# A change to a kernel

A Trainium2 kernel in Tile. Each change is traced through the code before it is run; then its result is given, and at the end why.

## The reference

~~~python
import numpy as np
import jax
import jax.numpy as jnp
def _softmax(x, axis=-1):
    return jax.nn.softmax(x, axis=axis)
def _gelu(x):
    return jax.nn.gelu(x, approximate=True)
def _silu(x):
    return jax.nn.silu(x)
def _sigmoid(x):
    return jax.nn.sigmoid(x)
def _layernorm(x, axis=-1, eps=1e-5):
    m = jnp.mean(x, axis=axis, keepdims=True)
    v = jnp.var(x, axis=axis, keepdims=True)
    return (x - m) / jnp.sqrt(v + eps)
def _scatter_add(tgt, idx, src, axis=0):
    return tgt.at[idx].add(src)
def _segment_sum(src, seg, n):
    return jax.ops.segment_sum(src, seg, n)
kernel_name = 'mk_adj_resnorm_d2_adj_256_4917a7'
def setup_inputs(seed: int = 0):
    np.random.seed(seed)
    _w = jnp.asarray
    def _rec_inputs():
        import jax
        import jax.numpy as jnp
        _gk = jax.random.key(seed)
        x = -0.0002928 + 1 * jax.random.normal(jax.random.fold_in(_gk, 1), (8, 2048, 256), jnp.float32)
        _a = jax.random.bernoulli(jax.random.fold_in(_gk, 2), 0.00390625, (2048, 2048))
        _a = jnp.logical_or(_a, jnp.swapaxes(_a, -1, -2))
        _a = jnp.logical_or(_a, jnp.eye(2048, dtype=bool))
        adj = _a.astype(jnp.int32)
        return x, adj
    x, adj = _rec_inputs()
    def _L0_gnn_setup():
        import jax, jax.numpy as jnp
        import numpy as np
        ALPHA = 0.2
        NEG_INF = -1000000000000.0
        key = jax.random.key(seed)
        k1, k2, k3, k4, k5 = jax.random.split(key, 5)
        B, N, C_in, C_out = (8, 2048, 256, 256)
        inp = jax.random.normal(k1, (B, N, C_in), dtype=jnp.float32)
        adj = jax.random.randint(k2, (N, N), 0, 2, dtype=jnp.int32)
        limit = 1.414 * np.sqrt(6.0 / (C_in + C_out))
        W1 = jax.random.uniform(k3, (C_in, C_out), jnp.float32, -limit, limit)
        W2 = jax.random.uniform(k4, (C_in, C_out), jnp.float32, -limit, limit)
        W3 = jax.random.uniform(k5, (C_in, C_out), jnp.float32, -limit, limit)
        return {'inp': inp, 'adj': adj, 'W1': W1, 'W2': W2, 'W3': W3}
    _L0_gnn_all = _L0_gnn_setup()
    _L0_gnn_in = {k: v for k, v in _L0_gnn_all.items() if k in ('W1', 'W2', 'W3', )}
    del _L0_gnn_all
    def _L1_gnn_setup():
        import jax, jax.numpy as jnp
        import numpy as np
        IN_DIM = 256
        OUT_DIM = 64
        NUM_HEADS = 4
        ALPHA = 0.2
        NEG_INF = -9000000000000000.0
        key = jax.random.key(seed)
        k1, k2, k3, k4 = jax.random.split(key, 4)
        B, N = (4, 2048)
        h = jax.random.normal(k1, (B, N, IN_DIM), dtype=jnp.float32)
        adj = jax.random.randint(k2, (N, N), 0, 2, dtype=jnp.int32)
        W = jax.random.normal(k3, (IN_DIM, NUM_HEADS * OUT_DIM), dtype=jnp.float32) * (1.0 / np.sqrt(IN_DIM))
        a = jax.random.normal(k4, (2 * OUT_DIM,), dtype=jnp.float32) * (1.0 / np.sqrt(2 * OUT_DIM))
        return {'h': h, 'adj': adj, 'W': W, 'a': a}
    _L1_gnn_all = _L1_gnn_setup()
    _L1_gnn_in = {k: v for k, v in _L1_gnn_all.items() if k in ('W', 'a', )}
    del _L1_gnn_all
    return {
        "x": x,
        "adj": adj,
        "L0_gnn_W1": _L0_gnn_in["W1"],
        "L0_gnn_W2": _L0_gnn_in["W2"],
        "L0_gnn_W3": _L0_gnn_in["W3"],
        "L1_gnn_W": _L1_gnn_in["W"],
        "L1_gnn_a": _L1_gnn_in["a"],
    }
def reference(x, adj, L0_gnn_W1, L0_gnn_W2, L0_gnn_W3, L1_gnn_W, L1_gnn_a):
    import jax
    import jax.numpy as jnp
    def _L0_gnn_ref(inp, adj, W1, W2, W3):
        import jax, jax.numpy as jnp
        import numpy as np
        ALPHA = 0.2
        NEG_INF = -1000000000000.0
        h1 = jnp.einsum('bnc,cd->bnd', inp, W1)
        h2 = jnp.einsum('bnc,cd->bnd', inp, W2)
        h3 = jnp.einsum('bnc,cd->bnd', inp, W3)
        e = jnp.einsum('bnd,bmd->bnm', h1, h2)
        e = jax.nn.leaky_relu(e, ALPHA)
        e = jnp.where(adj[None, :, :] > 0, e, NEG_INF)
        attention = jax.nn.softmax(e, axis=-1)
        h_prime = jnp.einsum('bnm,bmd->bnd', attention, h3)
        return jax.nn.relu(h_prime)
    def _L1_gnn_ref(h, adj, W, a):
        import jax, jax.numpy as jnp
        import numpy as np
        IN_DIM = 256
        OUT_DIM = 64
        NUM_HEADS = 4
        ALPHA = 0.2
        NEG_INF = -9000000000000000.0
        B, N, _ = h.shape
        H, D = (NUM_HEADS, OUT_DIM)
        q = (h @ W).reshape(B, N, H, D)
        a_src, a_dst = (a[:D], a[D:])
        e_src = jnp.einsum('bnhd,d->bnh', q, a_src)
        e_dst = jnp.einsum('bnhd,d->bnh', q, a_dst)
        e = e_src[:, :, None, :] + e_dst[:, None, :, :]
        e = jnp.where(e >= 0, e, ALPHA * e)
        mask = (adj > 0)[None, :, :, None]
        e = jnp.where(mask, e, NEG_INF)
        attn = jax.nn.softmax(e, axis=2)
        h_prime = jnp.einsum('bijh,bjhd->bihd', attn, q)
        return jax.nn.elu(h_prime.reshape(B, N, H * D))
    x = _layernorm(x + _L0_gnn_ref(x, adj, L0_gnn_W1, L0_gnn_W2, L0_gnn_W3), axis=-1)
    x = _layernorm(x + _L1_gnn_ref(x, adj, L1_gnn_W, L1_gnn_a), axis=-1)
    return x
_drawn_inputs = setup_inputs
def setup_inputs(seed=0):
    import zlib
    import numpy as np
    out = dict(_drawn_inputs(seed))
    spreads = {}
    factors = {}
    for name, (base, spread) in spreads.items():
        noise = np.random.default_rng([zlib.crc32(name.encode()), seed]).standard_normal(out[name].shape)
        drawn = base * np.exp(spread * noise) if base else spread * noise
        out[name] = jnp.asarray(drawn.astype(out[name].dtype))
    for name, factor in factors.items():
        out[name] = (out[name] * factor).astype(out[name].dtype)
    return out
~~~

## The kernel

This version passes the check below.

~~~python
from collections import deque
from contextlib import ExitStack
import concourse.bass as bass
import concourse.tile as tile
from concourse import mybir
from concourse.bass import ts
from concourse.masks import make_identity
from concourse._compat import with_exitstack
F32 = mybir.dt.float32
BF16 = mybir.dt.bfloat16
I32 = mybir.dt.int32
I16 = mybir.dt.int16
I8 = mybir.dt.int8
AF = mybir.ActivationFunctionType
ALU = mybir.AluOpType
AX = mybir.AxisListType
PSUM = bass.MemoryType.PSUM
AT = bass.IndirectOffsetOnAxis
P = 128
ALPHA = 0.2
EPS = 1e-5
H = 4
D = 64
MASKED = -127.0
DOWN = 2.0**-60
UP = 2.0**60
LOWEST = -3.0e38
SLOTS = (38, 24, 23, 21, 20, 19, 19, 18, 17, 17, 16, 15, 15, 14, 13, 12)
CHUNK = 2
RING = 16
LEAD = 5
class Weights:
    def __init__(self, nc, const, tmp, ps_tile, w1, w2, w3, wq, a, C, tag):
        KC = C // P
        self.ident = const.tile([P, P], F32, tag="ident", name=f"{tag}ident")
        make_identity(nc, self.ident)
        self.mhalf = const.tile([P, 1], F32, tag="mhalf", name=f"{tag}mhalf")
        nc.gpsimd.memset(self.mhalf, -0.5)
        self.w3 = const.tile([P, KC, C], F32, tag="w3", name=f"{tag}w3_sb")
        self.wqs = const.tile([P, KC, C + 2 * H], F32, tag="wqs", name=f"{tag}wqs")
        self.A = const.tile([P, KC, C], F32, tag="A", name=f"{tag}A")
        a_bc = const.tile([P, 2 * D], F32, tag="a_bc", name=f"{tag}a_bc")
        w12 = tmp.tile([P, 2, KC, C], F32, tag="t", name=f"{tag}w12")
        wT = tmp.tile([P, 2, KC, C], F32, tag="t", name=f"{tag}wT")
        for t, src in ((w12[:, 0], w1), (w12[:, 1], w2), (self.w3, w3)):
            nc.scalar.dma_start(t, src.rearrange("(k p) d -> p k d", p=P))
        nc.scalar.dma_start(self.wqs[:, :, :C], wq.rearrange("(k p) d -> p k d", p=P))
        nc.scalar.dma_start(a_bc, a.rearrange("(o d) -> o d", o=1).to_broadcast([P, 2 * D]))
        for i in range(2):
            pt = ps_tile(f"{tag}ps_w{i}")
            ptv = pt[:, : KC * C].rearrange("p (k d) -> p k d", k=KC)
            for kd in range(KC):
                for kc in range(KC):
                    nc.tensor.transpose(
                        ptv[:, kd, ts(kc, P)], w12[:, i, kc, ts(kd, P)], self.ident
                    )
            nc.vector.tensor_copy(wT[:, i], ptv)
        pa = ps_tile(f"{tag}ps_A")
        for kc in range(KC):
            for kd in range(KC):
                nc.tensor.matmul(
                    pa[:, ts(kc, C)],
                    lhsT=wT[:, 0, kd, ts(kc, P)],
                    rhs=wT[:, 1, kd, :],
                    start=(kd == 0),
                    stop=(kd == KC - 1),
                )
        nc.vector.tensor_copy(self.A, pa[:, : KC * C].rearrange("p (k d) -> p k d", k=KC))
        for k in range(KC):
            for j in range(2):
                prod = tmp.tile([P, H, D], F32, tag="t", name=f"{tag}wa_{k}_{j}")
                nc.vector.tensor_tensor(
                    prod,
                    self.wqs[:, k, :C].rearrange("p (h d) -> p h d", h=H),
                    a_bc[:, ts(j, D)].unsqueeze(1).to_broadcast([P, H, D]),
                    ALU.mult,
                )
                nc.vector.tensor_reduce(
                    self.wqs[:, k, C + j * H : C + (j + 1) * H], prod, AX.X, ALU.add
                )
    def rows_of(self, nc, const, j, C):
        self.wd = const.tile([P, C // P, P], F32, tag="wd", name="wd")
        nc.gpsimd.memset(self.wd, 0.0)
        for k in range(C // P):
            nc.vector.tensor_copy(
                self.wd[:, k, :].rearrange("p (h r) -> p h r", h=H)[:, :, 0],
                self.wqs[:, k, C + j * H : C + (j + 1) * H],
            )
@with_exitstack
def fast_path(
    ctx: ExitStack,
    tc: tile.TileContext,
    x: bass.AP,
    adj: bass.AP,
    w1: bass.AP,
    w2: bass.AP,
    w3: bass.AP,
    wq: bass.AP,
    a: bass.AP,
    out: bass.AP,
    flag: bass.AP,
):
    nc = tc.nc
    B, N, C = x.shape
    NT = N // P
    KC = C // P
    HB = B // 2
    HC = HB * C
    HG = HB * H
    HW = HC // 2
    QW = HW + HG // 2
    offs = [sum(SLOTS[:t]) for t in range(NT)]
    total = sum(SLOTS)
    const = ctx.enter_context(tc.tile_pool(name="const", bufs=1))
    ring = ctx.enter_context(tc.tile_pool(name="ring", bufs=RING))
    xop = ctx.enter_context(tc.tile_pool(name="xown", bufs=2))
    xrp = ctx.enter_context(tc.tile_pool(name="xres", bufs=4))
    gp = ctx.enter_context(tc.tile_pool(name="g", bufs=2))
    wp = ctx.enter_context(tc.tile_pool(name="wide", bufs=4))
    hsp = ctx.enter_context(tc.tile_pool(name="hs", bufs=2))
    ep = ctx.enter_context(tc.tile_pool(name="e", bufs=3))
    sp = ctx.enter_context(tc.tile_pool(name="small", bufs=4))
    ps = ctx.enter_context(tc.tile_pool(name="ps", bufs=4, space=PSUM))
    psa = ctx.enter_context(tc.tile_pool(name="psa", bufs=4, space=PSUM))
    def ps_tile(name):
        return ps.tile([P, 512], F32, tag="ps", name=name)
    def acc_tile(name):
        return psa.tile([P, 512], F32, tag="acc", name=name)
    def ring_tile(name):
        return ring.tile([P, CHUNK * 2 * QW], F32, tag="ring", name=name)
    def wide_tile(name):
        return wp.tile([P, 2 * QW], F32, tag="t", name=name)
    def gather(dst, table, index):
        nc.gpsimd.indirect_dma_start(
            out=dst, out_offset=None, in_=table, in_offset=AT(ap=index, axis=0)
        )
    def scatter(group, table, index, src):
        nc.gpsimd.engine_nop()
        ins = nc.gpsimd.indirect_dma_start(
            out=table, out_offset=AT(ap=index, axis=0), in_=src, in_offset=None
        )
        tc.declare_no_dep(ins.ins, group=group, reason="no row is written twice")
        tc.add_to_no_dep_group(group, ins.ins)
    xg = [tc.dram_tile([N, HC], F32, name=f"xg_{h}") for h in range(2)]
    edges = tc.dram_tile([N, N], F32, name="edges")
    x1s = [tc.dram_tile([N, HC], F32, name=f"x1s_{h}") for h in range(2)]
    qg = [tc.dram_tile([N, 2 * QW], F32, name=f"qg_{h}") for h in range(2)]
    own_d = [tc.dram_tile([N, HG], F32, name=f"own_{h}") for h in range(2)]
    meta_d = tc.dram_tile([N, 64], I32, name="meta_d")
    w = Weights(nc, const, wp, ps_tile, w1, w2, w3, wq, a, C, "")
    ident = w.ident
    adjs = []
    for it in range(NT):
        r = ring_tile(f"adj_{it}")[:, :N]
        nc.sync.dma_start(r.bitcast(I32), adj[ts(it, P), :])
        adjs.append(r)
    count = wp.tile([P, N], I16, tag="t", name="count")
    nc.gpsimd.iota(count, pattern=[[1, N]], base=1, channel_multiplier=0)
    ids = const.tile([P, NT], F32, tag="ids", name="ids")
    nc.gpsimd.iota(
        ids, pattern=[[P, NT]], base=0, channel_multiplier=1, allow_small_or_imprecise_dtypes=True
    )
    meta = hsp.tile([P, NT, 64], I32, tag="hs", name="meta")
    nc.gpsimd.memset(meta, 0)
    cap = const.tile([P, NT], F32, tag="cap", name="cap")
    for t in range(NT):
        nc.gpsimd.memset(cap[:, t : t + 1], float(SLOTS[t]))
    ones = const.tile([P, P], F32, tag="ones", name="ones")
    nc.gpsimd.memset(ones, 1.0)
    deg = const.tile([P, NT], F32, tag="deg", name="deg")
    junk = hsp.tile([P, N], BF16, tag="hs", name="junk")
    for it in range(NT):
        v = adjs[it]
        nc.vector.scalar_tensor_tensor(v, v.bitcast(I32), 0.0, count, ALU.is_gt, ALU.mult)
        nc.scalar.activation(junk, v, AF.Sign, accum_out=deg[:, it : it + 1])
        nc.sync.dma_start(edges[ts(it, P), :], v)
    for b in range(HB):
        nc.sync.dma_start(xg[0][:, ts(b, C)], x[b])
    key = const.tile([P, NT], F32, tag="key", name="key")
    nc.vector.scalar_tensor_tensor(key, deg, float(N), ids, ALU.mult, ALU.subtract)
    nkey = const.tile([P, NT], F32, tag="nkey", name="nkey")
    nc.vector.tensor_scalar_mul(nkey, key, -1.0)
    spread = ring_tile("spread")[:, :N]
    keys = ring_tile("keys")[:, :N]
    for c in range(NT // 4):
        nc.vector.tensor_tensor(
            spread[:, ts(c, 512)].rearrange("p (t n) -> p t n", t=4),
            ident.unsqueeze(1).to_broadcast([P, 4, P]),
            key[:, ts(c, 4)].unsqueeze(2).to_broadcast([P, 4, P]),
            ALU.mult,
        )
        pk = ps_tile(f"ps_key_{c}")
        nc.tensor.matmul(pk, lhsT=ones, rhs=spread[:, ts(c, 512)], start=True, stop=True)
        nc.scalar.copy(keys[:, ts(c, 512)], pk)
    rank = const.tile([P, NT], F32, tag="rank", name="rank")
    ranki = const.tile([P, NT], I32, tag="ranki", name="ranki")
    sign = const.tile([P, NT // 2], F32, tag="sign", name="sign")
    nc.vector.tensor_copy(meta[:, :, 0], ids)
    nc.vector.tensor_copy(meta[:, :, 1], deg)
    junk1 = ring_tile("junk1")[:, :N]
    for it in range(NT):
        if it % 2 == 0:
            nc.vector.tensor_scalar(
                junk1, keys, key[:, it : it + 1], 0.0, ALU.is_gt, ALU.add,
                accum_out=rank[:, it : it + 1],
            )
            continue
        i = it // 2
        nc.scalar.activation(
            junk, keys, AF.Sign, bias=nkey[:, it : it + 1], accum_out=sign[:, i : i + 1]
        )
        nc.vector.tensor_scalar(
            rank[:, it : it + 1], sign[:, i : i + 1], 0.5, 0.5 * (N - 1), ALU.mult, ALU.add
        )
        nc.vector.tensor_copy(ranki[:, it - 1 : it + 1], rank[:, it - 1 : it + 1])
        for j in (it - 1, it):
            scatter("meta", meta_d[:, :], ranki[:, j : j + 1], meta[:, j, :])
    metas = wp.tile([P, NT, 64], I32, tag="t", name="metas")
    nc.sync.dma_start(metas, meta_d.rearrange("(t p) n -> p t n", p=P))
    order = const.tile([P, NT], I32, tag="order", name="order")
    nc.vector.tensor_copy(order, metas[:, :, 0])
    degs = const.tile([P, NT], F32, tag="degs", name="degs")
    nc.vector.tensor_copy(degs, metas[:, :, 1])
    orderR = const.tile([P, NT, 2], I32, tag="orderR", name="orderR")
    orderP = const.tile([P, NT, 2], I32, tag="orderP", name="orderP")
    oidx = const.tile([P, 2, 2, NT, 2], I32, tag="oidx", name="oidx")
    cofs = const.tile([P, 1], F32, tag="cofs", name="cofs")
    idx = const.tile([P, total], I32, tag="idx", name="idx")
    idx2 = const.tile([P, 2, SLOTS[0]], I32, tag="idx2", name="idx2")
    neg = const.tile([P, total], F32, tag="neg", name="neg")
    high = const.tile([P, 1], F32, tag="high", name="high")
    nc.vector.tensor_scalar(high, ids[:, 0:1], 63.5, None, ALU.is_gt)
    nc.vector.tensor_scalar_mul(cofs, high, 2.0 * N)
    meta_r = meta_d.rearrange("(t r p) n -> p t r n", r=2, p=64)
    for c in range(2):
        nc.sync.dma_start(orderR[64 * c : 64 * c + 64], meta_r[:, :, :, 0])
    nc.vector.tensor_scalar(orderP, orderR, 2.0, high, ALU.mult, ALU.add)
    def checks():
        worst = wide_tile("worst")[:, :P]
        nc.gpsimd.memset(worst, 0.0)
        bad = const.tile([P, 2 * NT], F32, tag="bad", name="bad")
        nc.vector.tensor_tensor(bad[:, :NT], degs, cap, ALU.is_gt)
        nc.vector.tensor_scalar(bad[:, NT:], degs, 0.5, None, ALU.is_lt)
        nc.vector.tensor_reduce(worst[:, 0:1], bad, AX.X, ALU.max)
        yield
        pb = ps_tile("ps_bad")
        nc.tensor.transpose(pb[:, :P], worst, ident)
        yield
        most = const.tile([P, 1], F32, tag="most", name="most")
        nc.vector.tensor_reduce(most[0:1, :], pb[0:1, :P], AX.X, ALU.max)
        nc.vector.tensor_copy(flag, most[0:1, :])
        yield
        for h in range(2):
            for j in range(2):
                nc.vector.tensor_scalar(
                    oidx[:, h, j], orderR, cofs, float((h * HB + j) * N), ALU.add, ALU.add
                )
    def layernorm(y, dst, name):
        st = sp.tile([P, HB, nc.vector.BN_STATS_DIM], F32, tag="st", name=f"st_{name}", bufs=2)
        mv = sp.tile([P, HB, nc.vector.BN_AGGR_DIM], F32, tag="mv", name=f"mv_{name}")
        for b in range(HB):
            nc.vector.bn_stats(st[:, b, :], y[:, b, :])
            nc.vector.bn_aggr(mv[:, b, :], st[:, b, :])
            if b % 2 == 1:
                yield
        rstd = sp.tile([P, HB], F32, tag="rstd", name=f"rstd_{name}")
        nc.gpsimd.tensor_scalar_add(rstd, mv[:, :, 1], EPS)
        nc.gpsimd.tensor_tensor(rstd, rstd, w.mhalf.to_broadcast([P, HB]), ALU.pow)
        yield
        nmr = sp.tile([P, HB], F32, tag="nmr", name=f"nmr_{name}")
        nc.vector.scalar_tensor_tensor(nmr, mv[:, :, 0], -1.0, rstd, ALU.mult, ALU.mult)
        yield
        for b in range(HB):
            nc.scalar.activation(
                dst[:, b, :], y[:, b, :], AF.Identity,
                bias=nmr[:, b : b + 1], scale=rstd[:, b : b + 1],
            )
            if b % 2 == 1:
                yield
    def transposed(src, name, dst):
        for i in range(2):
            pt = ps_tile(f"ps_t_{name}_{i}")
            for j in range(4):
                nc.tensor.transpose(pt[:, ts(j, P)], src[:, ts(4 * i + j, P)], ident)
            yield
            nc.scalar.copy(dst[:, ts(i, 512)], pt)
        yield
    def projected(srcT, weight, name, evict):
        for i in range(2):
            pp = ps_tile(f"ps_p_{name}_{i}")
            for j in range(2):
                for k in range(KC):
                    nc.tensor.matmul(
                        pp[:, ts(j, C)],
                        lhsT=srcT[:, ts((2 * i + j) * KC + k, P)],
                        rhs=weight[:, k, :],
                        start=(k == 0),
                        stop=(k == KC - 1),
                    )
            yield
            evict(i, pp)
        yield
    class Unit:
        def __init__(self, layer, h, t):
            self.layer, self.h, self.t = layer, h, t
            self.K = SLOTS[t]
            self.name = f"{layer}_{h}_{t}"
            wide = self.K <= RING * CHUNK * 3 // 4
            self.parts = [(0, HB, None)] if wide else [(2 * q, 2, q) for q in range(2)]
            self.chunks = [[] for _ in self.parts]
            self.p = [None] * len(self.parts)
            self.ready = False
    scored, tabled = [0], [0]
    evictions = deque()
    clock = [0]
    credits = [RING]
    jobs = deque()
    def chunk_job(u, i, c):
        b0, nb, q = u.parts[i]
        size = CHUNK * HB // nb
        n = min(size, u.K - c * size)
        r = ring_tile(f"s_{u.name}_{i}_{c}")
        table = (xg, qg)[u.layer][u.h]
        w_ = table.shape[1] * nb // HB
        rows = r[:, : size * w_].rearrange("p (s w) -> p s w", s=size)
        table = table[:, :] if q is None else table.rearrange("n (q c) -> (n q) c", q=2)
        for s in range(n):
            k = c * size + s
            o = offs[u.t] + k
            gather(rows[:, s, :], table, idx[:, o : o + 1] if q is None else idx2[:, q, k : k + 1])
        u.chunks[i].append((rows, n, clock[0]))
    def pump():
        while jobs and credits[0] > 0 and jobs[0][0]():
            credits[0] -= 1
            jobs.popleft()[1]()
    listed = [False] * NT
    loaded = {}
    def list_job(t):
        r = ring_tile(f"nb_{t}")[:, :N]
        gather(r, edges[:, :], order[:, t : t + 1])
        loaded[t] = r
    def neighbours(t):
        K, o = SLOTS[t], offs[t]
        while t not in loaded:
            yield
        v = loaded[t]
        rounds = -(-K // 8)
        m = sp.tile([P, 40], F32, tag="m", name=f"m_{t}")
        for i in range(rounds):
            nc.vector.max(m[:, ts(i, 8)], v)
            yield
            if i + 1 < rounds:
                nc.vector.match_replace(v, m[:, ts(i, 8)], v, 0.0)
                yield
        credits[0] += 1
        nc.vector.tensor_scalar(idx[:, o : o + K], m[:, :K], 1.0, 0.0, ALU.subtract, ALU.max)
        nc.vector.tensor_scalar(neg[:, o : o + K], m[:, :K], 0.5, LOWEST, ALU.is_lt, ALU.mult)
        if t == 0:
            for q in range(2):
                nc.vector.tensor_scalar(
                    idx2[:, q, :], idx[:, :K], 2.0, float(q), ALU.mult, ALU.add
                )
        listed[t] = True
    def before0(u):
        xo = xop.tile([P, HC], F32, tag="xo", name=f"xo_{u.name}")
        gather(xo, xg[u.h][:, :], order[:, u.t : u.t + 1])
        u.xr = xrp.tile([P, 2, HW], F32, tag="xr", name=f"xr_{u.name}")
        for r in range(2):
            gather(
                u.xr[:, r, :],
                xg[u.h].rearrange("n (q c) -> (n q) c", q=2),
                orderP[:, u.t, r : r + 1],
            )
        for _ in range(4):
            yield
        xT = wide_tile(f"xT_{u.name}")
        yield from transposed(xo, f"x_{u.name}", xT)
        while scored[0] < u.index - 1:
            yield
        u.g = gp.tile([P, HC], F32, tag="g", name=f"g_{u.name}")
        yield from projected(
            xT, w.A, f"g_{u.name}", lambda i, pp: nc.scalar.copy(u.g[:, ts(i, 512)], pp)
        )
        u.ready = True
    def logits0(u):
        while not u.ready:
            yield 0
        for i, (b0, nb, q) in enumerate(u.parts):
            n, K, o = f"{u.name}_{i}", u.K, offs[u.t]
            size = CHUNK * HB // nb
            e = ep.tile([P, nb, K], F32, tag="e", name=f"e_{n}")
            for k in range(K):
                c, s = divmod(k, size)
                while len(u.chunks[i]) <= c:
                    yield 0
                while clock[0] < u.chunks[i][c][2] + 3:
                    yield 0
                rows = u.chunks[i][c][0]
                for b in range(nb):
                    jt = sp.tile([P, C], BF16, tag="j", name=f"j_{n}_{k}_{b}", bufs=1)
                    nc.vector.tensor_tensor_reduce(
                        out=jt,
                        in0=rows[:, s, ts(b, C)],
                        in1=u.g[:, ts(b0 + b, C)],
                        scale=1.0,
                        scalar=0.0,
                        op0=ALU.mult,
                        op1=ALU.add,
                        accum_out=e[:, b, k : k + 1],
                    )
                yield nb / HB
            p = e
            wide = [P, nb, K]
            nc.vector.scalar_tensor_tensor(p, e, ALPHA, e, ALU.mult, ALU.max)
            nc.vector.tensor_tensor(
                p, p, neg[:, o : o + K].unsqueeze(1).to_broadcast(wide), ALU.add
            )
            m = sp.tile([P, nb], F32, tag="m0", name=f"m0_{n}")
            nc.vector.tensor_reduce(m, p, AX.X, ALU.max)
            nc.vector.tensor_tensor(p, p, m.unsqueeze(2).to_broadcast(wide), ALU.subtract)
            nc.scalar.activation(p, p, AF.Exp)
            yield 0
            sm = sp.tile([P, nb], F32, tag="s0", name=f"s0_{n}")
            nc.vector.tensor_reduce(sm, p, AX.X, ALU.add)
            nc.vector.reciprocal(sm, sm)
            nc.vector.tensor_tensor(p, p, sm.unsqueeze(2).to_broadcast(wide), ALU.mult)
            u.p[i] = p
            yield 0
    def add_slot(u, acc, i, k, rows, s):
        b0, nb, q = u.parts[i]
        w_ = (HW, QW)[u.layer]
        for c in range(2) if q is None else (q,):
            for r in range(2):
                rr = slice(64 * r, 64 * r + 64)
                nc.tensor.matmul(
                    acc[r][64 * c : 64 * c + 64, :],
                    lhsT=ident[rr, rr],
                    rhs=rows[rr, s, (c - b0 // 2) * w_ : (c - b0 // 2) * w_ + HW],
                    start=(k == 0),
                    stop=(k == u.K - 1),
                    tile_position=(64 * r, 64 * c),
                )
    def sums0(u):
        acc = None
        for i, (b0, nb, q) in enumerate(u.parts):
            while u.p[i] is None:
                yield 0
            size = CHUNK * HB // nb
            if acc is None:
                acc = [acc_tile(f"acc_{u.name}_{r}") for r in range(2)]
            for k in range(u.K):
                c, s = divmod(k, size)
                rows, n, _ = u.chunks[i][c]
                for b in range(nb):
                    v = rows[:, s, ts(b, C)]
                    nc.scalar.activation(v, v, AF.Copy, scale=u.p[i][:, b, k : k + 1])
                while evictions:
                    evictions.popleft()()
                add_slot(u, acc, i, k, rows, s)
                if s == n - 1:
                    credits[0] += 1
                yield nb / HB
        def evict():
            u.hs = hsp.tile([P, HC], F32, tag="hs", name=f"hs_{u.name}")
            for r in range(2):
                nc.scalar.copy(u.hs[:, ts(r, HW)], acc[r])
        evictions.append(evict)
    def after0(u):
        h, t, n = u.h, u.t, u.name
        while evictions:
            evictions.popleft()()
        hs = u.hs
        hT = wide_tile(f"hT_{n}")
        yield from transposed(hs, f"h_{n}", hT)
        y = wide_tile(f"y0_{n}")[:, :HC]
        def residual(i, pp):
            nc.vector.scalar_tensor_tensor(
                y[:, ts(i, 512)], pp, 0.0, u.xr[:, i, :], ALU.max, ALU.add
            )
        yield from projected(hT, w.w3, f"h_{n}", residual)
        yb = y.rearrange("p (b c) -> p b c", b=HB)
        yield from layernorm(yb, yb, n)
        nc.sync.dma_start(x1s[h][ts(t, P), :], y)
        x1T = wide_tile(f"x1T_{n}")
        yield from transposed(y, f"x1_{n}", x1T)
        qrow = wide_tile(f"q_{n}").rearrange("p (r w) -> p r w", r=2)
        so = sp.tile([P, 2, HG // 2], F32, tag="so", name=f"so_{n}", bufs=2)
        for i in range(HB):
            r, j = divmod(i, 2)
            pq = ps_tile(f"ps_q_{n}_{i}")
            for k in range(KC):
                nc.tensor.matmul(
                    pq[:, : C + 2 * H],
                    lhsT=x1T[:, ts(i * KC + k, P)],
                    rhs=w.wqs[:, k, :],
                    start=(k == 0),
                    stop=(k == KC - 1),
                )
            yield
            nc.scalar.copy(qrow[:, r, ts(j, C)], pq[:, :C])
            nc.vector.tensor_copy(so[:, r, ts(j, H)], pq[:, C : C + H])
            nc.vector.tensor_copy(
                qrow[:, r, HW + j * H : HW + (j + 1) * H], pq[:, C + H : C + 2 * H]
            )
            if j == 1:
                yield
                scatter(
                    f"q{h}",
                    qg[h].rearrange("n (q c) -> (n q) c", q=2),
                    orderP[:, t, r : r + 1],
                    qrow[:, r, :],
                )
        for c in range(2):
            nc.sync.dma_start(
                own_d[h][ts(t, P), ts(c, HG // 2)].rearrange("(r p) g -> p r g", r=2),
                so[64 * c : 64 * c + 64],
            )
    def before1(u):
        h, t = u.h, u.t
        u.xr = xrp.tile([P, 2, HW], F32, tag="xr", name=f"xr_{u.name}")
        nc.sync.dma_start(u.xr.rearrange("p r c -> p (r c)"), x1s[h][ts(t, P), :])
        u.own = sp.tile([P, HG], F32, tag="own", name=f"own_{u.name}")
        nc.sync.dma_start(u.own, own_d[h][ts(t, P), :])
        u.ready = True
        yield
    def logits1(u):
        while not u.ready:
            yield 0
        K, o = u.K, offs[u.t]
        for i, (b0, nb, q) in enumerate(u.parts):
            n = f"{u.name}_{i}"
            size = CHUNK * HB // nb
            nh = nb // 2
            groups = nb * H
            wide = [P, K, groups]
            so = u.own[:, b0 * H : b0 * H + groups].rearrange("p (c g) -> p c g", c=nh)
            e = ep.tile(wide, F32, tag="e", name=f"e_{n}")
            for c in range(-(-K // size)):
                while len(u.chunks[i]) <= c:
                    yield 0
                while clock[0] < u.chunks[i][c][2] + 5:
                    yield 0
                rows, ns, _ = u.chunks[i][c]
                nc.vector.tensor_tensor(
                    e[:, c * size : c * size + ns, :].rearrange("p s (c g) -> p s c g", c=nh),
                    rows[:, :ns, :].rearrange("p s (c w) -> p s c w", c=nh)[:, :, :, HW:],
                    so.unsqueeze(1).to_broadcast([P, ns, nh, HG // 2]),
                    ALU.add,
                )
                yield ns * nb / HB
            p = e
            nc.vector.scalar_tensor_tensor(p, e, ALPHA, e, ALU.mult, ALU.max)
            nc.vector.tensor_tensor(
                p, p, neg[:, o : o + K].unsqueeze(2).to_broadcast(wide), ALU.add
            )
            yield 0
            m = sp.tile([P, HG], F32, tag="m1", name=f"m1_{n}")[:, :groups]
            nc.vector.tensor_reduce(m, p.rearrange("p k c -> p c k"), AX.X, ALU.max)
            nc.vector.tensor_tensor(p, p, m.unsqueeze(1).to_broadcast(wide), ALU.subtract)
            nc.scalar.activation(p, p, AF.Exp)
            yield 0
            yield 0
            sm = sp.tile([P, HG], F32, tag="s1", name=f"s1_{n}")[:, :groups]
            nc.vector.tensor_reduce(sm, p.rearrange("p k c -> p c k"), AX.X, ALU.add)
            nc.vector.reciprocal(sm, sm)
            pw = ps_tile(f"p_{n}")[:, : K * groups].rearrange("p (k c) -> p k c", k=K)
            nc.vector.tensor_tensor(pw, p, sm.unsqueeze(1).to_broadcast(wide), ALU.mult)
            u.p[i] = pw
            yield 0
    def sums1(u):
        acc = None
        while evictions:
            evictions.popleft()()
        for i, (b0, nb, q) in enumerate(u.parts):
            while u.p[i] is None:
                yield 0
            size = CHUNK * HB // nb
            nh = nb // 2
            if acc is None:
                acc = [acc_tile(f"acc_{u.name}_{r}") for r in range(2)]
            for c in range(-(-u.K // size)):
                rows, n, _ = u.chunks[i][c]
                k0 = c * size
                v = rows[:, :n, :].rearrange("p s (c w) -> p (s c) w", c=nh)
                v = v[:, :, :HW].rearrange("p a (g d) -> p a g d", d=D)
                pv = u.p[i][:, k0 : k0 + n, :].rearrange("p k (c g) -> p (k c) g", c=nh)
                nc.vector.tensor_tensor(
                    v, v, pv.unsqueeze(3).to_broadcast([P, n * nh, HG // 2, D]), ALU.mult
                )
                for s in range(n):
                    add_slot(u, acc, i, k0 + s, rows, s)
                    if s == n - 1:
                        credits[0] += 1
                    yield nb / HB
        u.acc = acc
    def after1(u):
        h, t, n = u.h, u.t, u.name
        ex = wide_tile(f"ex_{n}")[:, :HC]
        for r in range(2):
            nc.scalar.activation(ex[:, ts(r, HW)], u.acc[r], AF.Exp)
        nc.scalar.activation(ex, ex, AF.Relu, bias=ones[:, 0:1], scale=-1.0)
        yield
        yield
        y = u.xr.rearrange("p r c -> p (r c)")
        nc.vector.tensor_tensor(y, y, ex, ALU.subtract)
        yield
        for r in range(2):
            nc.vector.scalar_tensor_tensor(
                u.xr[:, r, :], u.acc[r], 0.0, u.xr[:, r, :], ALU.max, ALU.add
            )
        yield
        o = wide_tile(f"o_{n}")[:, :HC].rearrange("p (b c) -> p b c", b=HB)
        yield from layernorm(y.rearrange("p (b c) -> p b c", b=HB), o, n)
        for r in range(2):
            for j in range(2):
                scatter(
                    "out",
                    out.rearrange("b n c -> (b n) c"),
                    oidx[:, h, j, t, r : r + 1],
                    o[:, 2 * r + j, :],
                )
            yield
    up = list(range(NT))[::-1]
    units = [Unit(0, h, t) for h in range(2) for t in up]
    units += [Unit(1, 0, t) for t in up] + [Unit(1, 1, t) for t in up[::-1]]
    for j, u in enumerate(units):
        if j == 0:
            for t in up[:3]:
                jobs.append((lambda: True, lambda t=t: list_job(t)))
        elif j + 2 < NT:
            t = up[j + 2]
            jobs.append((lambda: True, lambda t=t: list_job(t)))
        for i, (b0, nb, q) in enumerate(u.parts):
            size = CHUNK * HB // nb
            for c in range(-(-u.K // size)):
                jobs.append(
                    (
                        lambda u=u: listed[u.t] and (u.layer == 0 or tabled[0] >= NT * (u.h + 1)),
                        lambda u=u, i=i, c=c: chunk_job(u, i, c),
                    )
                )
    for j, u in enumerate(units):
        u.index = j
    before = (before0, before1)
    logits = (logits0, logits1)
    sums = (sums0, sums1)
    after = (after0, after1)
    ahead = [0.0]
    def all_logits():
        for u in units:
            yield from logits[u.layer](u)
            scored[0] += 1
    def finish(u):
        yield from after[u.layer](u)
        if u.layer == 0:
            tabled[0] += 1
    stream = all_logits()
    queues = [deque() for _ in range(3)]
    starts, ends, lists = queues
    def tick(limit):
        pump()
        for _ in range(2):
            if ahead[0] < limit:
                ahead[0] += next(stream, 0)
        for queue in queues:
            for _ in range(min(len(queue), 2)):
                if queue and next(queue[0], queue) is queue:
                    queue.popleft()
        clock[0] += 1
    for t in up[:3]:
        lists.append(neighbours(t))
    for u in units[:2]:
        starts.append(before[u.layer](u))
    ends.append(checks())
    for j, u in enumerate(units):
        if j + 2 < len(units):
            v = units[j + 2]
            starts.append(before[v.layer](v))
        if 0 < j and j + 2 < NT:
            lists.append(neighbours(up[j + 2]))
        while len(ends) > 1:
            tick(0)
        if 2 <= j < 10:
            b, half = divmod(j - 2, 2)
            n = ts(half, N // 2)
            nc.sync.dma_start(xg[1][n, ts(b, C)], x[HB + b, n])
        left = float(u.K)
        for share in sums[u.layer](u):
            ahead[0] -= share
            left -= share
            tick(left + units[min(j + 1, len(units) - 1)].K + LEAD)
        ends.append(finish(u))
    while any(queues):
        tick(0)
@with_exitstack
def general_path(
    ctx: ExitStack,
    tc: tile.TileContext,
    x: bass.AP,
    adj: bass.AP,
    w1: bass.AP,
    w2: bass.AP,
    w3: bass.AP,
    wq: bass.AP,
    a: bass.AP,
    out: bass.AP,
):
    nc = tc.nc
    B, N, C = x.shape
    NT = N // P
    KC = C // P
    NCH = N // 512
    const = ctx.enter_context(tc.tile_pool(name="gconst", bufs=1))
    maskp = ctx.enter_context(tc.tile_pool(name="gmask", bufs=1))
    xp = ctx.enter_context(tc.tile_pool(name="gxrow", bufs=NT))
    widep = ctx.enter_context(tc.tile_pool(name="gwide", bufs=2 * H))
    valp = ctx.enter_context(tc.tile_pool(name="gval", bufs=1))
    tp = ctx.enter_context(tc.tile_pool(name="gt", bufs=4))
    ptp = ctx.enter_context(tc.tile_pool(name="gpT", bufs=2))
    ep = ctx.enter_context(tc.tile_pool(name="gepi", bufs=2))
    sp = ctx.enter_context(tc.tile_pool(name="gsmall", bufs=8))
    ps = ctx.enter_context(tc.tile_pool(name="gps", bufs=3, space=PSUM))
    psa = ctx.enter_context(tc.tile_pool(name="gpsa", bufs=2, space=PSUM))
    def ps_tile(name):
        return ps.tile([P, 1024], F32, tag="ps", name=name)
    def wide_tile(name):
        return widep.tile([P, N], F32, tag="wide", name=name)
    w = Weights(nc, const, tp, ps_tile, w1, w2, w3, wq, a, C, "g")
    w.rows_of(nc, const, 1, C)
    ident = w.ident
    mask = maskp.tile([P, NT, N], I8, tag="mask", name="gmask")
    for it in range(NT):
        t = tp.tile([P, N], I32, tag="t", name=f"gadj_{it}")
        nc.scalar.dma_start(t, adj[ts(it, P), :])
        nc.vector.tensor_scalar(mask[:, it, :], t, 0.0, MASKED, ALU.is_le, ALU.mult)
    def batch(b):
        xrows = []
        for it in range(NT):
            t = xp.tile([P, C], F32, tag="x", name=f"gx_{it}")
            nc.sync.dma_start(t, x[b, ts(it, P), :])
            xrows.append(t)
        def transpose_rows(dst, name):
            for g in range(NT // 4):
                pt = ps_tile(f"gps_x_{name}_{g}").rearrange("p (k n) -> p k n", k=KC)
                for j in range(4):
                    for k in range(KC):
                        nc.tensor.transpose(
                            pt[:, k, ts(j, P)], xrows[4 * g + j][:, ts(k, P)], ident
                        )
                nc.vector.tensor_copy(dst[0][:, ts(g, 512)], pt[:, 0, :])
                nc.scalar.copy(dst[1][:, ts(g, 512)], pt[:, 1, :])
        def transpose_p(t, name):
            pT = ptp.tile([P, NT, P], F32, tag="pT", name=f"gpT_{name}")
            for half in range(2):
                pt = ps_tile(f"gps_t_{name}_{half}").rearrange("p (j n) -> p j n", n=P)
                for j in range(8):
                    nc.tensor.transpose(pt[:, j, :], t[:, ts(half * 8 + j, P)], ident)
                nc.scalar.copy(pT[:, ts(half, 8), :], pt)
            return pT
        def masked_max(t, it, name):
            mx = sp.tile([P, 1], F32, tag="mx", name=f"gmx_{name}")
            nc.vector.tensor_tensor_reduce(
                out=t,
                in0=mask[:, it, :],
                in1=t,
                scale=UP,
                scalar=LOWEST,
                op0=ALU.add,
                op1=ALU.max,
                accum_out=mx,
            )
            nm = sp.tile([P, 1], F32, tag="nm", name=f"gnm_{name}")
            nc.vector.tensor_scalar_mul(nm, mx, -1.0)
            return nm
        def layernorm(y, dst, name):
            st = sp.tile([P, nc.vector.BN_STATS_DIM], F32, tag="st", name=f"gst_{name}")
            nc.vector.bn_stats(st, y)
            mv = sp.tile([P, nc.vector.BN_AGGR_DIM], F32, tag="mv", name=f"gmv_{name}")
            nc.vector.bn_aggr(mv, st)
            rstd = sp.tile([P, 1], F32, tag="rstd", name=f"grstd_{name}")
            nc.gpsimd.tensor_scalar_add(rstd, mv[:, 1:2], EPS)
            nc.gpsimd.tensor_tensor(rstd, rstd, w.mhalf, ALU.pow)
            nc.vector.tensor_scalar(dst, y, mv[:, 0:1], rstd, ALU.subtract, ALU.mult)
        xT = [wide_tile(f"gxT_{k}") for k in range(KC)]
        transpose_rows(xT, "0")
        gT = [wide_tile(f"ggT_{k}") for k in range(KC)]
        for k2 in range(KC):
            for c2 in range(NCH // 2):
                pg = ps_tile(f"gps_g_{k2}_{c2}")
                for j in range(2):
                    for k in range(KC):
                        nc.tensor.matmul(
                            pg[:, ts(j, 512)],
                            lhsT=w.A[:, k, ts(k2, P)],
                            rhs=xT[k][:, ts(2 * c2 + j, 512)],
                            start=(k == 0),
                            stop=(k == KC - 1),
                        )
                nc.scalar.copy(gT[k2][:, ts(c2, 1024)], pg)
        h3 = valp.tile([P, NT, C], F32, tag="val", name="gh3")
        for g in range(NT // 4):
            ph = ps_tile(f"gps_h_{g}").rearrange("p (j d) -> p j d", d=C)
            for j in range(4):
                for k in range(KC):
                    nc.tensor.matmul(
                        ph[:, j, :],
                        lhsT=xT[k][:, ts(4 * g + j, P)],
                        rhs=w.w3[:, k, :],
                        start=(k == 0),
                        stop=(k == KC - 1),
                    )
            nc.scalar.copy(h3[:, ts(g, 4), :], ph)
        for it in range(NT):
            t = tp.tile([P, N], F32, tag="t", name=f"gt0_{it}")
            for half in range(2):
                pe = ps_tile(f"gps_e_{it}_{half}")
                for j in range(2):
                    for k in range(KC):
                        nc.tensor.matmul(
                            pe[:, ts(j, 512)],
                            lhsT=gT[k][:, ts(it, P)],
                            rhs=xT[k][:, ts(2 * half + j, 512)],
                            start=(k == 0),
                            stop=(k == KC - 1),
                        )
                nc.scalar.mul(t[:, ts(half, 1024)], pe, DOWN)
            nc.vector.scalar_tensor_tensor(t, t, ALPHA, t, ALU.mult, ALU.max)
            nm = masked_max(t, it, f"0_{it}")
            sm = sp.tile([P, 1], F32, tag="sm0", name=f"gsm0_{it}")
            nc.scalar.activation(t, t, AF.Exp, bias=nm, accum_out=sm)
            pT = transpose_p(t, f"0_{it}")
            acc = psa.tile([P, 512], F32, tag="acc", name=f"gacc0_{it}")[:, :C]
            for j in range(NT):
                nc.tensor.matmul(
                    acc, lhsT=pT[:, j, :], rhs=h3[:, j, :], start=(j == 0), stop=(j == NT - 1)
                )
            rs = sp.tile([P, 1], F32, tag="rs0", name=f"grs0_{it}")
            nc.vector.reciprocal(rs, sm)
            u = ep.tile([P, C], F32, tag="u", name=f"gu0_{it}")
            nc.scalar.activation(u, acc, AF.Relu, scale=rs)
            y = ep.tile([P, C], F32, tag="y", name=f"gy0_{it}")
            nc.vector.tensor_tensor(y, u, xrows[it], ALU.add)
            layernorm(y, xrows[it], f"0_{it}")
        xT = [wide_tile(f"gx1T_{k}") for k in range(KC)]
        transpose_rows(xT, "1")
        dT = tp.tile([P, N], F32, tag="t", name="gdT")
        for c2 in range(NCH // 2):
            pd = ps_tile(f"gps_d_{c2}")
            for j in range(2):
                for k in range(KC):
                    nc.tensor.matmul(
                        pd[:, ts(j, 512)],
                        lhsT=w.wd[:, k, :],
                        rhs=xT[k][:, ts(2 * c2 + j, 512)],
                        start=(k == 0),
                        stop=(k == KC - 1),
                    )
            nc.scalar.mul(dT[:, ts(c2, 1024)], pd, DOWN)
        q = valp.tile([P, NT, C], F32, tag="val", name="gq")
        s = sp.tile([P, NT, H], F32, tag="s", name="gs", bufs=1)
        for g in range(NT // 2):
            pq = ps_tile(f"gps_q_{g}").rearrange("p (j d) -> p j d", j=2)
            for j in range(2):
                for k in range(KC):
                    nc.tensor.matmul(
                        pq[:, j, : C + H],
                        lhsT=xT[k][:, ts(2 * g + j, P)],
                        rhs=w.wqs[:, k, : C + H],
                        start=(k == 0),
                        stop=(k == KC - 1),
                    )
            nc.vector.tensor_scalar_mul(
                s[:, ts(g, 2), :], pq[:, :, C : C + H], (1.0 - ALPHA) * DOWN
            )
            nc.scalar.copy(q[:, ts(g, 2), :], pq[:, :, :C])
        d1, d2 = [], []
        for h in range(H):
            d1.append(wide_tile(f"gd1_{h}"))
            nc.gpsimd.partition_broadcast(d1[h], dT[32 * h : 32 * h + 1, :])
            d2.append(wide_tile(f"gd2_{h}"))
            nc.vector.tensor_scalar_mul(d2[h], d1[h], ALPHA)
        for it in range(NT):
            sm = sp.tile([P, H], F32, tag="sm1", name=f"gsm1_{it}")
            acc = psa.tile([P, 512], F32, tag="acc", name=f"gacc1_{it}")[:, :C]
            for h in range(H):
                t = tp.tile([P, N], F32, tag="t", name=f"gt1_{it}_{h}")
                nc.vector.scalar_tensor_tensor(
                    t, d1[h], s[:, it, h : h + 1], d2[h], ALU.add, ALU.max
                )
                nm = masked_max(t, it, f"1_{it}_{h}")
                nc.scalar.activation(t, t, AF.Exp, bias=nm, accum_out=sm[:, h : h + 1])
                pT = transpose_p(t, f"1_{it}_{h}")
                for j in range(NT):
                    nc.tensor.matmul(
                        acc[:, ts(h, D)],
                        lhsT=pT[:, j, :],
                        rhs=q[:, j, ts(h, D)],
                        start=(j == 0),
                        stop=(j == NT - 1),
                    )
            rs = sp.tile([P, H], F32, tag="rs1", name=f"grs1_{it}")
            nc.vector.reciprocal(rs, sm)
            u = ep.tile([P, C], F32, tag="u", name=f"gu1_{it}")
            nc.vector.tensor_tensor(
                u.rearrange("p (h d) -> p h d", h=H),
                acc.rearrange("p (h d) -> p h d", h=H),
                rs.unsqueeze(2).to_broadcast([P, H, D]),
                ALU.mult,
            )
            n = ep.tile([P, C], F32, tag="n", name=f"gn_{it}")
            nc.vector.tensor_scalar_min(n, u, 0.0)
            nc.scalar.activation(n, n, AF.Exp)
            y = ep.tile([P, C], F32, tag="y", name=f"gy1_{it}")
            nc.vector.scalar_tensor_tensor(y, n, -1.0, xrows[it], ALU.add, ALU.add)
            nc.vector.scalar_tensor_tensor(y, u, 0.0, y, ALU.max, ALU.add)
            layernorm(y, xrows[it], f"1_{it}")
            nc.sync.dma_start(out[b, ts(it, P), :], xrows[it])
    with tc.For_i(0, B, 1) as b:
        batch(b)
@with_exitstack
def kernel_body(
    ctx: ExitStack,
    tc: tile.TileContext,
    x: bass.AP,
    adj: bass.AP,
    w1: bass.AP,
    w2: bass.AP,
    w3: bass.AP,
    wq: bass.AP,
    a: bass.AP,
    out: bass.AP,
):
    nc = tc.nc
    flagp = ctx.enter_context(tc.tile_pool(name="flag", bufs=1))
    flag = flagp.tile([1, 1], I32, tag="flag", name="flag")
    fast_path(tc, x, adj, w1, w2, w3, wq, a, out, flag)
    again = nc.values_load(
        flag, min_val=0, max_val=1, skip_runtime_bounds_check_because="a comparison gave it"
    )
    with tc.If(again > 0):
        general_path(tc, x, adj, w1, w2, w3, wq, a, out)
_INS = ["x", "adj", "L0_gnn_W1", "L0_gnn_W2", "L0_gnn_W3", "L1_gnn_W", "L1_gnn_a"]
def kernel(**inputs):
    import numpy as _np
    import concourse.bacc as _bacc
    import concourse.tile as _tile
    from concourse import mybir as _mybir
    from concourse.bass_utils import run_bass_kernel_spmd as _run
    nc = _bacc.Bacc("TRN2", target_bir_lowering=False, num_devices=1)
    arrays, args = {}, []
    for name in _INS:
        v = _np.ascontiguousarray(inputs[name])
        arrays[f"in_{name}_dram"] = v
        args.append(
            nc.dram_tensor(
                f"in_{name}_dram", v.shape, _mybir.dt.from_np(v.dtype), kind="ExternalInput"
            ).ap()
        )
    shape = tuple(inputs["x"].shape)
    args.append(nc.dram_tensor("out_0_dram", shape, F32, kind="ExternalOutput").ap())
    with _tile.TileContext(nc) as tc:
        kernel_body(tc, *args)
    r = _run(nc, [arrays], core_ids=[0])
    return r.results[0]["out_0_dram"]
~~~

## The check

Each version is built for the chip and then run in the instruction-level simulator with its race detector on. The run must end, and the outputs must be finite and agree with the reference within bounds. A version can fail by a data race, a semaphore race, a deadlock, NaN or inf, wrong values, a read of memory that it has not written, or a refusal by the build. The simulator fills memory that was never written with NaN and refuses most reads of bytes that still belong to an earlier tile. Tile gives a tile its slot at its first write; tiles of one tag take their slots in the order in which the code first writes them, while other ready work may be reordered; a deadlock over slots is found when the kernel is built.

## Change 1, to the kernel above

~~~diff
--- before.py
+++ after.py
@@ -29,6 +29,7 @@
 CHUNK = 2
 RING = 16
 LEAD = 5
+FAR = float(2**16)
 class Weights:
     def __init__(self, nc, const, tmp, ps_tile, w1, w2, w3, wq, a, C, tag):
         KC = C // P
@@ -132,7 +133,8 @@
         return wp.tile([P, 2 * QW], F32, tag="t", name=name)
     def gather(dst, table, index):
         nc.gpsimd.indirect_dma_start(
-            out=dst, out_offset=None, in_=table, in_offset=AT(ap=index, axis=0)
+            out=dst, out_offset=None, in_=table, in_offset=AT(ap=index, axis=0),
+            bounds_check=table.shape[0] - 1, oob_is_err=False,
         )
     def scatter(group, table, index, src):
         nc.gpsimd.engine_nop()
@@ -353,8 +355,12 @@
                 nc.vector.match_replace(v, m[:, ts(i, 8)], v, 0.0)
                 yield
         credits[0] += 1
-        nc.vector.tensor_scalar(idx[:, o : o + K], m[:, :K], 1.0, 0.0, ALU.subtract, ALU.max)
         nc.vector.tensor_scalar(neg[:, o : o + K], m[:, :K], 0.5, LOWEST, ALU.is_lt, ALU.mult)
+        far = sp.tile([P, 40], F32, tag="far", name=f"far_{t}", bufs=2)[:, :K]
+        nc.vector.tensor_scalar(far, m[:, :K], 0.5, FAR, ALU.is_lt, ALU.mult)
+        nc.vector.scalar_tensor_tensor(
+            idx[:, o : o + K], m[:, :K], 1.0, far, ALU.subtract, ALU.add
+        )
         if t == 0:
             for q in range(2):
                 nc.vector.tensor_scalar(
~~~

### Trace

1. The diff, hunk by hunk.
 - `FAR = float(2**16)` adds a constant, 65536.0.
 - `gather` gains `bounds_check=table.shape[0] - 1, oob_is_err=False`. It touches every gather: ring chunk rows, ring neighbour lists, `xo`, `xr`.
 - `neighbours` drops the clamp `ALU.subtract, ALU.max`, adds a `far` tile (pool `small`, 2 bufs, [P, 40] F32), and writes `idx` as (m - 1) + far.

2. Operands and space. `far` is SBUF F32, written by VectorE and read by the next VectorE instruction, and Tile supplies the wait. Each generator writes and reads it without a yield between.
 Bytes per partition:
 - ring 16 × 8320 = 133120
 - wide 4 × 4160 = 16640
 - xown 8192, xres 16384, g 8192, hs 8192
 - e 3 × 1536 = 4608
 - const and flag about 12160
 - small about 2880 before, plus 320 now

 The total is about 210688, against about 208 KiB. It fits.

3. Index values. For a real neighbour with m = 5: far = 0, idx = 4. For padding with m = 0: far = 65536, idx = -1 + 65536 = 65535, exact in fp32 and I32. With `idx2`, 65535 × 2 + q = 131070 or 131071. The limits are 2047, or 4095 for the split table. Padding is therefore always out of range, and real indices always in range. Gathers through `order` and `orderP` stay within 2047 and 4095, so `xo`, `xr` and the lists are complete.

4. Does padding occur? Each edge has symmetric probability near 2/256, so the mean degree is about 17. Tile 15 has `SLOTS` 12 and holds the 128 lowest degrees, so many of its partitions have fewer than 12 neighbours. Sorting leaves padding in other tiles too.

5. What does a skipped row leave? `oob_is_err=False` suppresses the error. Nothing in the code writes the destination otherwise: `chunk_job` takes `ring_tile(...)` and issues only the gathers, with no memset. Before the change, index 0 brought a real row into each padded partition. Now those partition bytes of the new tile have no writer. The Trainium skill does not say what an indirect DMA does with an out-of-range index; the names `bounds_check` and `oob_is_err` indicate a skip.

6. First trip in layer 0: unit (0, 0, 15), K = 12, six chunks of 2 slots. Each row is 1024 floats, so a chunk fills columns 0..2047. `logits0` reads `rows[:, s, ts(b, C)]` over all 128 partitions. For a node of degree 8, slots 8 to 11 (chunks 4 and 5) were not written by this tile. All 16 ring slots held `adj_0` to `adj_15`, and some later held `spread`, `keys`, `junk1` or a list, so these bytes are an earlier tile's.

7. Could the arithmetic make that harmless? The old values are finite (masks, counts, keys). `neg` adds -3.0e38, Exp gives 0, and `sums0` multiplies by 0, so the weighted sum would be right for finite leftovers. The masking is applied after the read, though, so it does not avoid reading another tile's bytes. The numeric suspicion closes for layer 0; the ownership one does not.

8. Layer 1. Rows are 2 × QW = 1040 floats, so slot s = 1 spans columns 1040..2079. Earlier ring users stop at column 2047: lists and adjacency are `[:, :N]`, layer 0 chunks are 2 × 1024, and unit t = 0 is 4 × 512. Columns 2048..2079 are thus unwritten at a ring slot's first layer 1 use. `logits1` reads `[:, :, :, HW:]`; for s = 1, c = 1 that is columns 2072..2079. In a padded partition this is NaN fill, and NaN + LOWEST stays NaN through Exp and the reciprocal. Masking by adding or multiplying by zero cannot remove it. That fault comes later than step 6.

9. Order between engines. The gathers still name the same destinations, so the dependency edges from gather to reader remain; `credits` is incremented as before. No semaphore, PSUM or slot order changes.

10. Weighing. The layer 1 NaN is certain if skipped rows are left alone. The layer 0 read of bytes left by `adj`, `keys` or list tiles is met earlier. If the whole destination were counted as written despite the skip, NaN would be the first sign instead. The forecast is a refused read of stale bytes in a layer 0 chunk, with NaN as the runner-up.

Verdict before the run: it reads memory that it has not written, or goes out of bounds (chance of passing: 5 in 100).

### Result

The version produced NaN or inf.

~~~text
NonfiniteError: s_1_0_15_0_2_17117 has 16 nan elements, 0.390625%
~~~

## Trying a fix

Step 8 found this. `s_1_0_15_0_2` is layer 1, half 0, t = 15, chunk 2; 16 of 4096 elements (0.390625%) likely are columns 2072..2079 in two partitions. Zeroing `rows` before the gathers supplies every skipped row, and covers step 6's layer 0 leftovers too.

~~~diff
--- before.py
+++ after.py
@@ -326,4 +326,5 @@
         w_ = table.shape[1] * nb // HB
         rows = r[:, : size * w_].rearrange("p (s w) -> p s w", s=size)
+        nc.gpsimd.memset(rows[:, :n, :], 0.0)
         table = table[:, :] if q is None else table.rearrange("n (q c) -> (n q) c", q=2)
         for s in range(n):
~~~

Each chunk now starts as zeros in all rows that are read, so a skipped row gives a finite logit, `neg` masks it and its weight is 0. The memset takes the slot where the first gather did, on the same engine, and `credits` still guarantees that the earlier uses were issued. No space is added. The new risks are the added write-after-write edges and a different schedule; both are left to Tile, so a pass is likely. Chance of passing: 87 in 100.

The patched version passed the check.

The run confirms that zeroing the rows before the gathers removes the NaN; the patched version was not run on a chip. The patch cures the fault in both layers, since every row a chunk later reads is written first. It keeps the out-of-range index and the skip. A chunk's gathers now wait for its memset, also where no slot is padding.

## Why change 1 failed

The rule: a gather that skips an out-of-range index leaves that row's old bytes in place, and masking applied after the read cancels finite leftovers only. It follows from the message and the code. Before the change `ALU.max` with 0.0 turned padding into index 0, so every row was written. On a chip the failing version's harm would depend on what SBUF held: a NaN or Inf pattern would spread, while a moderate finite value would not.

The trace in hindsight. The forecast was wrong: it put a refused read of stale bytes first. Step 8 nevertheless found the real cause, with the exact columns, and step 10 ranked it second.

Step 7, "the ownership one does not", is false as a prediction of the check: layer 0 ran without a refusal, on finite leftovers.

Step 10's forecast, "a refused read of stale bytes in a layer 0 chunk", is false for the same reason: the layer 0 read does come earlier, but it was not refused, and the first failure was the layer 1 NaN. Its "certain if skipped rows are left alone" held.

The result settles step 5's open doubt, since skipped rows are left alone. It also settles step 10's alternative: the read was not refused. That the gather's destination counts as wholly written is likely, not shown.

To carry over. When a gather begins to skip out-of-range rows, ask what a skipped row can hold: values that are not finite, or bytes that no earlier tile wrote, as where a later tile of the tag is wider than the earlier ones. Masking by addition or by a zero weight cancels only finite leftovers.
